# A change to a kernel

A Trainium2 kernel in Tile. Each change is traced through the code before it is run; then its result is given, and at the end why.

## The inputs

From the reference program:

~~~python
kernel_name = 'mk_cond_resid_d2_seqx_r4_e79b26'
~~~

The reference program's inputs, by name, type and shape:

~~~text
x: float32 [2, 1024, 256]
cond_1024: float32 [2, 256]
L0_cond_W_in: float32 [256, 256]
L0_cond_b_in: float32 [256]
L0_cond_Wih0: float32 [768, 256]
L0_cond_Whh0: float32 [768, 256]
L0_cond_bih0: float32 [768]
L0_cond_bhh0: float32 [768]
L0_cond_Wih1: float32 [768, 256]
L0_cond_Whh1: float32 [768, 256]
L0_cond_bih1: float32 [768]
L0_cond_bhh1: float32 [768]
L0_cond_W_out: float32 [256, 256]
L0_cond_b_out: float32 [256]
L0_cond_W_gate: float32 [256, 256]
L0_cond_b_gate: float32 [256]
L1_cond_router_W: float32 [512, 8]
L1_cond_router_bias: float32 [8]
L1_cond_w1: float32 [256, 512]
L1_cond_w3: float32 [256, 512]
L1_cond_w2: float32 [512, 256]
L1_cond_W1e: float32 [8, 256, 256]
L1_cond_W2e: float32 [8, 256, 256]
~~~

## The kernel

This version passes the check below. Parts that the changes do not touch are left out, as marked.

~~~python
from contextlib import ExitStack
import concourse.bass as bass
import concourse.tile as tile
from concourse import mybir
from concourse.masks import make_identity
from concourse._compat import with_exitstack
FP = mybir.dt.float32
BF = mybir.dt.bfloat16
I32 = mybir.dt.int32
F16 = mybir.dt.float16
AF = mybir.ActivationFunctionType
ALU = mybir.AluOpType
AX = mybir.AxisListType
PSUM = bass.MemoryType.PSUM
P = 128
B = 2
T = 1024
D = 256
KD = D // P
N = B * T
HS = 512
KS = HS // P
E = 8
Q = 4
U = D // Q
WIDE = 6 * U + 8
R = P // Q
J = R // B
S = T // J
AHEAD = (64, 44)
LAG = 2
TOL = 2.0**-18
TB = 512
GS = 8
MB = 256
NT = N // P
BIG = 3.0e38
NB = 2 * NT + E - 1
IDS = 8
NW = -(-NB // IDS)
ROWS = 32
EARLY = 2
B_IN, B_OUT, B_GATE, COND, RBIAS = 0, 2, 4, 6, 10
PACKED = 18
@with_exitstack
def gru_moe(ctx, tc, xT, vec, bias, w_in, wih0, whh0, wih1, whh1, w_out, w_gate, router, w1, w3, w2, w1e, w2e, out):
    nc = tc.nc
    const = ctx.enter_context(tc.tile_pool(name="const", bufs=1))
    def weights(src, k, m, name, pool=const):
        t = pool.tile([P, k, m], FP, name=name)
        nc.sync.dma_start(out=t, in_=src.rearrange("(k p) m -> p k m", p=P))
        return t
    def by_sum(ps):
        return ps[:, 0 : 6 * U].rearrange("p (u c) -> p c u", c=6)
    def cols(i):
        return slice(R * i, R * (i + 1))
    vec_sb = const.tile([P, PACKED], FP, name="vec_sb")
    nc.scalar.dma_start(out=vec_sb, in_=vec)
    w_in_sb = weights(w_in, KD, D, "w_in_sb")
    x_sb = const.tile([P, KD, N], FP, name="x_sb")
    xT_v = xT.rearrange("(k p) n -> p k n", p=P)
    def load_x(n0, n):
        nc.sync.dma_start(out=x_sb[:, :, n0 : n0 + n], in_=xT_v[:, :, n0 : n0 + n])
    load_x(0, MB)
    hs1 = const.tile([P, KD, N], FP, name="h1")
    count = const.tile([P, 1], I32, name="count")
    inputs = const.tile([P, S, 4, U], FP, name="inputs")
    room = inputs.rearrange("p s c u -> p s (c u)")
    ident = const.tile([P, P], FP, name="ident")
    make_identity(nc, ident)
    ones = const.tile([P, 1], FP, name="ones")
    nc.vector.memset(ones, 1.0)
    warm = const.tile([P, 1], FP, name="warm")
    nc.scalar.activation(warm, ones, AF.Sigmoid)
    mix_bias = const.tile([P, KD, B], FP, name="mix_bias")
    for k in range(KD):
        nc.vector.tensor_scalar(
            mix_bias[:, k, :],
            vec_sb[:, COND + k * B : COND + (k + 1) * B],
            vec_sb[:, B_IN + k : B_IN + k + 1],
            None,
            ALU.add,
        )
    class Steps:
        def __init__(self, stack, tag, on_pe, rest_of_x):
            def pool(name, **kw):
                return stack.enter_context(tc.tile_pool(name=name + tag, **kw))
            self.gru_only = gru_only = pool("gru_only", bufs=1)
            self.edge = edge = pool("edge", bufs=1)
            self.step_pool = pool("step", bufs=3)
            self.p_step, self.p_work = pool("p_step", bufs=1, space=PSUM), pool("p_work", bufs=4, space=PSUM)
            self.sums, self.rows, self.states, self.starts, self.start_rows = ({} for _ in range(5))
            self.both = [edge.tile([P, 2, 3, U], FP, name=f"both{layer}") for layer in range(2)]
            def load_bias(layer):
                nc.sync.dma_start(out=self.both[layer].rearrange("p i g u -> p (i g u)"), in_=bias[layer])
            load_bias(0)
            wih0_sb = weights(wih0, KD, 3 * D, "wih0_sb", gru_only)
            whh0_sb = weights(whh0, KD, 3 * D, "whh0_sb", gru_only)
            rest_of_x()
            load_bias(1)
            wih1_sb = weights(wih1, KD, 3 * D, "wih1_sb", gru_only)
            whh1_sb = weights(whh1, KD, 3 * D, "whh1_sb", gru_only)
            self.wih, self.whh = (wih0_sb, wih1_sb), (whh0_sb, whh1_sb)
            self.parts, self.sum_bias = {}, {}
            if on_pe:
                self.parted()
            self.mixed_pool = pool("mixed", bufs=2)
        def bank(self, name):
            return self.p_work.tile([P, TB], FP, name=name, tag="work")
        def sum_of_biases(self, layer, less_z=False):
            both = self.both[layer]
            bt = self.sum_bias[layer] = self.gru_only.tile([P, 4, U], FP, name=f"bt{layer}")
            nc.vector.tensor_copy(bt[:, 0, :], both[:, 1, 2, :])
            nc.vector.tensor_tensor(bt[:, 1:3, :], both[:, 0, 0:2, :], both[:, 1, 0:2, :], ALU.add)
            nc.vector.tensor_copy(bt[:, 3, :], both[:, 0, 2, :])
            if less_z:
                nc.vector.tensor_scalar(bt[:, 2, :], bt[:, 2, :], -1.0, None, ALU.mult)
            return bt
        def negate(self, engine, weights_sb, i):
            part = weights_sb.rearrange("p k (q g u) -> p (k q) g u", q=Q, g=3)[:, :, i, :]
            engine.tensor_scalar(part, part, -1.0, None, ALU.mult)
        def parted(self):
            self.picks = self.gru_only.tile([P, Q, R], BF, name="picks")
            nc.gpsimd.memset(self.picks, 0.0)
            for q in range(Q):
                nc.gpsimd.memset(self.picks[32 * q : 32 * q + 3, q, :], 1.0)
            upto = self.gru_only.tile([P, 3], FP, name="upto")
            nc.vector.memset(upto, 0.0)
# ... lines 129 to 131 left out
            only = self.gru_only.tile([P, 3], FP, name="only")
            nc.vector.tensor_copy(only, upto)
            nc.vector.tensor_tensor(only[:, 1:3], upto[:, 1:3], upto[:, 0:2], ALU.subtract)
            for layer in range(2):
                bt = self.sum_of_biases(layer)
                part = self.gru_only.tile([P, 4, U], BF, name=f"part{layer}")
                for i in range(3):
                    rounded = self.edge.tile([P, 4, U], BF, name=f"rounded{layer}{i}")
                    nc.vector.tensor_copy(rounded, bt)
                    if i < 2:
                        rest = self.edge.tile([P, 4, U], FP, name=f"rest{layer}{i}")
                        nc.vector.tensor_tensor(rest, bt, rounded, ALU.subtract)
                        bt = rest
                    if i == 0:
                        nc.vector.tensor_scalar(part, rounded, only[:, 0:1], None, ALU.mult)
                    else:
                        nc.vector.scalar_tensor_tensor(part, rounded, only[:, i : i + 1], part, ALU.mult, ALU.add)
                self.parts[layer] = part
        def mix(self, n0):
            mixed = self.mixed_pool.tile([P, KD, MB], FP, name="mixed")
            def piece(m):
                ps = self.bank("ps_mix")[:, 0:MB]
                def products():
                    for k in range(KD):
                        last = nc.tensor.matmul(
                            out=ps,
                            lhsT=w_in_sb[:, k, m * P : (m + 1) * P],
                            rhs=x_sb[:, k, n0 : n0 + MB],
                            start=(k == 0),
                            stop=(k == KD - 1),
                        )
                    return last
                def rest(b):
                    of = ps.rearrange("p (s b j) -> p s b j", b=B, j=J)
                    to = mixed[:, m, :].rearrange("p (s b j) -> p s b j", b=B, j=J)
                    nc.scalar.activation(to[:, :, b, :], of[:, :, b, :], AF.Tanh, bias=mix_bias[:, m, b : b + 1])
                return products, lambda: rest(0), lambda: rest(1)
            return mixed, [piece(m) for m in range(KD)]
        def times_input(self, layer, out, given, start, given_by_act=False, halves=range(KD)):
            for k in halves:
                for q in range(Q):
                    last = nc.tensor.matmul(
                        out=out[cols(q), :, :],
                        lhsT=given(k),
                        rhs=self.wih[layer][:, k, q * 3 * U : (q + 1) * 3 * U].rearrange("p (g u) -> p g u", g=3),
                        start=start and k == 0,
# ... lines 178 to 180 left out
                    )
            return last
        def begin(self, layer, given):
            ps = self.sums[layer] = self.p_step.tile([P, WIDE], FP, name=f"ps_step{layer}", bufs=2)
            for q in range(Q):
                nc.tensor.matmul(
                    out=by_sum(ps)[cols(q), 0:4, :],
                    lhsT=self.picks[:, q, :],
                    rhs=self.parts[layer],
                    start=True,
                    stop=False,
                    tile_position=(0, 32 * q),
                )
            self.times_input(layer, by_sum(ps)[:, 1:4, :], given, False)
        def add_state(self, layer, given_by_act=False):
            for k in range(KD):
                for q in range(Q):
                    nc.tensor.matmul(
                        out=by_sum(self.sums[layer])[cols(q), 0:3, :],
                        lhsT=self.states[layer][:, k, :],
                        rhs=self.whh[layer][:, k, q * 3 * U : (q + 1) * 3 * U].rearrange("p (g u) -> p g u", g=3),
                        start=False,
                        stop=(k == KD - 1),
                        tile_position=(0, 32 * q),
                        skip_group_check=given_by_act,
                    )
        def finish(self, layer, to):
            ps, h = self.sums[layer], self.rows[layer]
            def new(name, width=U):
                return self.step_pool.tile([P, width], FP, name=f"{name}{layer}")
            a, s, n, zh, zn, row = (new(name) for name in ("a", "s", "n", "zh", "zn", "row"))
            sums = by_sum(ps)
            r, z = new("r"), new("z")
            nc.scalar.activation(r, sums[:, 1, :], AF.Sigmoid)
            nc.scalar.activation(z, sums[:, 2, :], AF.Sigmoid)
            nc.vector.tensor_tensor(a, sums[:, 0, :], r, ALU.mult)
            nc.vector.tensor_tensor(s, a, sums[:, 3, :], ALU.add)
            nc.scalar.activation(n, s, AF.Tanh)
            nc.vector.tensor_tensor(zh, z, h, ALU.mult)
            nc.vector.scalar_tensor_tensor(zn, z, 1.0, n, ALU.subtract, ALU.mult)
            nc.vector.tensor_tensor(row, zh, zn, ALU.subtract)
            nc.vector.transpose(to, row)
            self.rows[layer], self.states[layer] = row, to
        def finish_scanned(self, layer, to, tick, before_n, after_n, between):
            ps, h = self.sums[layer], self.rows[layer]
            sums = by_sum(ps)
            gates = self.gates[layer][tick % 2]
            nc.scalar.activation(gates[:, :, :, 1], sums[:, 1:3, :], AF.Sigmoid)
            s = ps[:, 4 : 4 + 6 * U : 3]
            nc.vector.tensor_tensor_scan(
                s,
                gates[:, 0, :, :].rearrange("p u i -> p (u i)"),
                ps[:, 0 : 6 * U : 3],
                0.0,
                ALU.mult,
                ALU.add,
            )
            n = self.step_pool.tile([P, U, 2], FP, name=f"n{layer}")
            before_n()
            nc.scalar.activation(n[:, :, 0], s[:, 1 : 2 * U : 2], AF.Tanh, scale=-1.0)
            after_n()
            nc.vector.scalar_tensor_tensor(n[:, :, 1], gates[:, 1, :, 1], 1.0, h, ALU.subtract, ALU.mult)
            between()
            row = self.step_pool.tile([P, U, 2], FP, name=f"row{layer}")
            nc.vector.tensor_tensor_scan(
                row.rearrange("p u i -> p (u i)"),
                gates[:, 1, :, :].rearrange("p u i -> p (u i)"),
                n.rearrange("p u i -> p (u i)"),
                0.0,
                ALU.mult,
                ALU.subtract,
            )
            nc.vector.transpose(to, row[:, :, 1])
            self.rows[layer], self.states[layer] = row[:, :, 1], to
    later = {}
    def load_later():
        for name, src, k, m in (
            ("w_gate", w_gate, KD, D),
            ("w_out", w_out, KD, D),
            ("router", router, 2 * KD, E),
            ("w1", w1, KD, HS),
            ("w3", w3, KD, HS),
            ("w2", w2, KS, D),
            ("w1e", w1e, E * KD, D),
            ("w2e", w2e, E * KD, D),
        ):
            later[name] = weights(src, k, m, name + "_sb")
    dram = ctx.enter_context(tc.tile_pool(name="dram", bufs=1, space=bass.MemoryType.DRAM))
    front = Front(tc, const, dram, room, hs1, x_sb, vec_sb, ident, later)
    with ExitStack() as stack:
        g = Steps(stack, "", on_pe=False, rest_of_x=lambda: load_x(MB, TB - MB))
        g.gates = [
            [g.gru_only.tile([P, 2, U, 2], FP, name=f"gates{layer}{i}") for i in range(2)] for layer in range(2)
        ]
        for pair in g.gates:
            for t in pair:
                nc.gpsimd.memset(t, 0.0)
        for n0 in range(TB, N, TB):
            load_x(n0, TB)
        load_later()
        edge = g.edge
        h0_pool = stack.enter_context(tc.tile_pool(name="h0", bufs=4))
        zero_state = g.gru_only.tile([P, KD, R], FP, name="zero_state")
        nc.vector.memset(zero_state, 0.0)
        zero_row = g.gru_only.tile([P, U], FP, name="zero_row")
        nc.vector.memset(zero_row, 0.0)
        of_state = g.sum_of_biases(0, less_z=True)[:, 0, :].unsqueeze(1).to_broadcast([P, MB // R, U])
        def spread(i):
            nc.vector.tensor_copy(inputs[:, i * (MB // R) : (i + 1) * (MB // R), 0, :], of_state)
        spread(0)
        def input_piece(i):
            ps = g.bank("ps_in")[:, 0 : 3 * U].rearrange("p (c u) -> p c u", c=3)
            def products():
                at = i * R % MB
                mixed = mixes[i * R // MB]
                return g.times_input(0, ps, lambda k: mixed[:, k, at : at + R], True)
            def rest():
                nc.vector.tensor_tensor(inputs[:, i, 1:4, :], ps, g.sum_bias[0][:, 1:4, :], ALU.add)
            return products, rest, lambda: None
        banks = [[g.p_step.tile([P, WIDE], FP, name=f"ps_step{layer}{i}") for i in range(2)] for layer in range(2)]
        zeros = g.gru_only.tile([P, 6 * U], BF, name="zeros")
        nc.vector.memset(zeros, 0.0)
        for bank in (banks[0] + banks[1]) * 3:
            for q in range(Q):
                nc.tensor.matmul(
                    out=bank[cols(q), 0 : 6 * U],
                    lhsT=zeros[:, 0:R],
                    rhs=zeros,
                    start=True,
                    stop=True,
                    tile_position=(0, 32 * q),
                )
        def given(layer, name, end):
            t = edge.tile([P, KD, R], FP, name=f"{name}{layer}")
            nc.gpsimd.memset(t, 0.0)
            for b in range(B):
                nc.vector.tensor_copy(t[:, :, b * J + 1 : (b + 1) * J], end[:, :, b * J : (b + 1) * J - 1])
            return t
        def turned(state, name):
            t = edge.tile([P, U], FP, name=name)
            nc.vector.transpose(t, state.rearrange("p k r -> p (k r)"))
            return t
        def fit(layer):
            off = edge.tile([P, KD, R], FP, name=f"off{layer}")
            nc.vector.tensor_tensor(off, given(layer, "end", g.states[layer]), g.starts[layer], ALU.subtract)
            off = turned(off, f"off_row{layer}")
            most = edge.tile([P, 2], FP, name=f"most{layer}")
            nc.vector.tensor_reduce(most[:, 0:1], off, AX.X, ALU.max, apply_absolute_value=True)
            nc.vector.tensor_reduce(most[:, 1:2], g.start_rows[layer], AX.X, ALU.max, apply_absolute_value=True)
            t = edge.tile([P, 1], FP, name=f"fit{layer}")
            nc.vector.scalar_tensor_tensor(t, most[:, 1:2], TOL, most[:, 0:1], ALU.mult, ALU.is_ge)
            return t
        def position(layer, tick):
            return tick - AHEAD[0] - LAG * layer
        def runs(layer, tick):
            return -AHEAD[layer] <= position(layer, tick) < S
        def prepare(layer, tick):
            if runs(layer, tick):
                return nc.scalar.copy(
                    by_sum(banks[layer][tick % 2])[:, 0:4, :],
                    g.sum_bias[1] if layer else inputs[:, position(0, tick) % S, :, :],
                )
        def feed(tick, halves):
            if halves and runs(1, tick):
                fed = h0[tick - LAG]
                return g.times_input(
                    1, by_sum(banks[1][tick % 2])[:, 1:4, :], lambda k: fed[:, k, :], False, True, halves
                )
        def let_wait(ins, copied):
            if ins is not None and copied is not None:
                sync = mybir.DependencyInfo(mybir.DependencyClass.Sync, mybir.DependencyReason.DATA)
                tc.add_manual_dep(ins.ins, copied.ins.name, sync, reason="the next product adds to it")
        fits, h0 = [], {}
        mixes = {}
        def mix_pieces():
            for i, n0 in enumerate(range(0, N, MB)):
                mixes[i], pieces = g.mix(n0)
                yield from pieces
        def input_pieces():
            for i in range(S):
                yield input_piece(i)
        mixing, making = mix_pieces(), input_pieces()
        def take(pieces, n):
            return [p for _, p in zip(range(n), pieces)]
        def work_of(tick):
            return take(in_turn, 1 if runs(1, tick) else 2)
        def do(pieces, part):
            for piece in pieces:
                last = piece[part]()
            return last if pieces else None
        def pieces_in_turn():
            for _ in range(MB // R, S, MB // R):
                for which in (mixing, making, mixing, *[making] * (MB // R - 1)):
                    yield from take(which, 1)
            yield from making
        for piece in take(mixing, 2):
            for part in piece:
                part()
        g.negate(nc.vector, g.wih[0], 1)
        for piece in take(making, 1):
            for part in piece:
                part()
        g.negate(nc.vector, g.whh[0], 2)
        prepare(0, 0)
        for piece in take(making, 1):
            for part in piece:
                part()
        in_turn = pieces_in_turn()
        places = {}
        def place(tick, where, what):
            places.setdefault((tick, where), []).append(what)
        def placed(tick, where):
            last = None
            for what in places.pop((tick, where), ()):
                last = what()
            return last
        def plan(group):
            first = AHEAD[0] + LAG + (group + 1) * GS
            for i, (m, b) in enumerate((m, b) for m in range(KD) for b in range(B)):
                place(first + i, "product", lambda m=m, b=b: front.products(g.bank, group, m, b))
            for i in range(2 * KD):
                m, half = divmod(i, 2)
                place(first + 2 * m + 2, f"scan{half}", lambda m=m, half=half: front.add_x(group, m, half))
            for i in range(2):
                tile = group * GS * R // P + i
                place(first + 5 + i, "product", lambda tile=tile: front.turn(g.bank, tile))
                place(first + 6 + i, "n0", lambda tile=tile: front.keep(tile))
                place(first + 6 + i, "scan0", lambda tile=tile: front.keep_logits(tile))
            place(first + 7, "end", lambda: front.give(group))
        for group in range(S // GS - 1):
            plan(group)
        g.negate(nc.gpsimd, g.wih[1], 1)
        g.negate(nc.gpsimd, g.whh[1], 2)
        with tc.manual_schedule():
            for tick in range(AHEAD[0] + S + LAG):
                now = [layer for layer in range(2) if runs(layer, tick)]
                for layer in now:
                    if layer not in g.states:
                        g.states[layer], g.rows[layer] = zero_state, zero_row
                    elif position(layer, tick) == 0:
                        g.starts[layer] = g.states[layer] = given(layer, "start", g.states[layer])
                        g.start_rows[layer] = g.rows[layer] = turned(g.starts[layer], f"start_row{layer}")
                work = work_of(tick)
                busy = work or (tick, "product") in places
                copied = []
                for layer in now:
                    g.sums[layer] = banks[layer][tick % 2]
                    g.add_state(layer, True)
                    if layer == 0:
                        last = do(work, 0) or placed(tick, "product")
                        if not busy:
                            feed(tick + 1, [0])
                        to = h0[tick] = h0_pool.tile([P, KD, R], FP, name="h0")
                        g.finish_scanned(
                            0,
                            to,
                            tick,
                            lambda: placed(tick, "n0"),
                            lambda: copied.append(prepare(0, tick + 1)),
                            lambda: (do(work if 1 in now else [], 1), placed(tick, "scan0")),
                        )
                    else:
                        last = feed(tick + 1, range(KD) if busy or 0 not in now else [1])
                        if 0 not in now:
                            placed(tick, "product")
                        to = hs1[:, :, cols(position(1, tick) % S)]
                        g.finish_scanned(
                            1,
                            to,
                            tick,
                            lambda: 0 in now or placed(tick, "n0"),
                            lambda: prepare(1, tick + LAG),
                            lambda: (0 in now or placed(tick, "scan0"), placed(tick, "scan1")),
                        )
                if 1 not in now:
                    do(work, 1)
                    if 0 < tick + 1 < N // MB:
                        spread(tick + 1)
                    elif tick + 1 == N // MB:
                        g.sum_of_biases(1, less_z=True)
                    elif tick == 12:
                        front.prepare(g.bank)
                    prepare(1, tick + LAG)
                    last = feed(tick + 1, range(KD)) or last
                do(work, 2)
                placed(tick, "end")
                if copied:
                    let_wait(last, copied[0])
                for layer in now:
                    if position(layer, tick) == S - 1:
                        fits.append(fit(layer))
            front.all_of(g.bank, S // GS - 1)
            assert not places
        nc.vector.tensor_tensor(fits[0], fits[0], fits[1], ALU.mult)
        ps = g.bank("ps_fit")[:, 0:1]
        nc.tensor.matmul(out=ps[0:1, :], lhsT=fits[0], rhs=ones, start=True, stop=True)
        nc.vector.tensor_copy(count[0:1, :], ps[0:1, :])
    moe(tc, "", front, out)
    n_fit = nc.values_load(count[0:1, 0:1], min_val=0, max_val=P)
    with tc.If(n_fit < P):
        with ExitStack() as stack:
            g = Steps(stack, "_turn", on_pe=True, rest_of_x=lambda: load_x(0, N))
            all_mixed = room[:, 0 : KD * N // D, :].rearrange("p (k s) d -> p k (s d)", k=KD)
            for n0 in range(0, N, MB):
                mixed, pieces = g.mix(n0)
                for piece in pieces:
                    for part in piece:
                        part()
                nc.vector.tensor_copy(all_mixed[:, :, n0 : n0 + MB], mixed)
            turn_rows = [g.edge.tile([P, U], FP, name=f"turn_row{layer}") for layer in range(2)]
            turn_states = [g.edge.tile([P, KD, R], FP, name=f"turn_state{layer}") for layer in range(2)]
            column = g.edge.tile([P, KD, R], FP, name="column")
            for t in (*turn_rows, *turn_states, column):
                nc.vector.memset(t, 0.0)
            with tc.For_i(0, T, 1) as t:
# ... lines 496 to 501 left out
                for layer in range(2):
                    g.rows[layer], g.states[layer] = turn_rows[layer], turn_states[layer]
                    g.begin(layer, lambda k: (column, turn_states[0])[layer][:, k, :])
                    g.add_state(layer)
                    g.finish(layer, turn_states[layer])
                    nc.vector.tensor_copy(turn_rows[layer], g.rows[layer])
# ... lines 508 to 510 left out
            for group in range(S // GS):
                front.all_of(g.bank, group)
        moe(tc, "_turn", front, out)
class Front:
    def __init__(self, tc, const, dram, room, h1, x_sb, vec_sb, ident, later):
        self.tc, self.room, self.h1, self.x1, self.vec_sb, self.ident = tc, room, h1, x_sb, vec_sb, ident
        self.later, self.ps = later, {}
        self.gated_out = const.tile([P, B, KD, D], FP, name="gated_out")
        self.gate = const.tile([P, KD, B], FP, name="gate")
        self.cond_b = const.tile([P, KD, P // R, B, J], FP, name="cond_b")
        self.context = const.tile([P, E], FP, name="context")
        self.logits = const.tile([P, NT, E], FP, name="logits")
        self.base = room[:, 0:NT, :]
        self.given = dram.tile([N, D], FP, name="given")
        self.back = dram.tile([NB * P, D], FP, name="back")
    def prepare(self, bank):
        nc, vec_sb, later = self.tc.nc, self.vec_sb, self.later
        ps = bank("ps_gate")
        of_gate = ps[:, 0 : KD * B].rearrange("p (k b) -> p k b", b=B)
        for m in range(KD):
            for k in range(KD):
                nc.tensor.matmul(
                    out=of_gate[:, m, :],
                    lhsT=later["w_gate"][:, k, m * P : (m + 1) * P],
                    rhs=vec_sb[:, COND + k * B : COND + (k + 1) * B],
                    start=(k == 0),
                    stop=(k == KD - 1),
                )
        for m in range(KD):
            nc.scalar.activation(
                self.gate[:, m, :], of_gate[:, m, :], AF.Sigmoid, bias=vec_sb[:, B_GATE + m : B_GATE + m + 1]
            )
        nc.vector.tensor_scalar(self.gate, self.gate, 1.0, None, ALU.add)
        for b in range(B):
            for k in range(KD):
                nc.vector.tensor_scalar(
                    self.gated_out[:, b, k, :], later["w_out"][:, k, :], self.gate[:, k, b : b + 1], None, ALU.mult
                )
        for k in range(KD):
            for b in range(B):
                i = COND + k * B + b
                nc.vector.tensor_copy(
                    self.cond_b[:, k, :, b, :], vec_sb[:, i : i + 1].unsqueeze(2).to_broadcast([P, P // R, J])
                )
        ps = bank("ps_context")[:, 0:E]
        for k in range(KD):
            nc.tensor.matmul(
                out=ps,
                lhsT=self.cond_b[:, k, :, :, :].rearrange("p s b j -> p (s b j)"),
                rhs=later["router"][:, KD + k, :],
                start=(k == 0),
                stop=(k == KD - 1),
            )
        nc.vector.tensor_copy(self.context, ps)
    def tokens(self, group, m, half=None):
        n0, n = group * GS * R, GS * R
        if half is not None:
            n0, n = n0 + half * n // 2, n // 2
        return self.x1[:, m, n0 : n0 + n], self.ps[group, m][:, n0 - group * GS * R : n0 - group * GS * R + n]
    def products(self, bank, group, m, b):
        nc, n = self.tc.nc, GS * R
        if b == 0:
            self.ps[group, m] = bank("ps_x1")[:, 0:n]
        for k in range(KD):
            last = nc.tensor.matmul(
                out=self.ps[group, m].rearrange("p (s b j) -> p s b j", b=B, j=J)[:, :, b, :],
                lhsT=self.gated_out[:, b, k, m * P : (m + 1) * P],
# ... lines 578 to 580 left out
            )
        return last
    def add_x(self, group, m, half=None):
        x, ps = self.tokens(group, m, half)
        self.tc.nc.vector.scalar_tensor_tensor(x, ps, self.vec_sb[:, B_OUT + m : B_OUT + m + 1], x, ALU.add, ALU.add)
    def turn(self, bank, j):
        nc = self.tc.nc
        ps = self.ps[j] = bank("ps_tok")[:, 0 : D + E]
        for k in range(KD):
            nc.tensor.transpose(ps[:, k * P : (k + 1) * P], self.x1[:, k, j * P : (j + 1) * P], self.ident)
        for k in range(KD):
            last = nc.tensor.matmul(
                out=ps[:, D : D + E],
                lhsT=self.x1[:, k, j * P : (j + 1) * P],
                rhs=self.later["router"][:, k, :],
                start=(k == 0),
                stop=(k == KD - 1),
            )
        return last
    def keep(self, j):
        self.tc.nc.scalar.copy(self.base[:, j, :], self.ps[j][:, 0:D])
    def keep_logits(self, j):
        self.tc.nc.vector.tensor_copy(self.logits[:, j, :], self.ps.pop(j)[:, D : D + E])
    def give(self, group):
        n0, n = group * GS * R, GS * R
        self.tc.nc.sync.dma_start(
            out=self.given[n0 : n0 + n, :].rearrange("(j p) d -> p j d", p=P),
            in_=self.base[:, n0 // P : (n0 + n) // P, :],
        )
    def all_of(self, bank, group):
        for m in range(KD):
            for b in range(B):
                self.products(bank, group, m, b)
            self.add_x(group, m)
        tiles = range(group * GS * R // P, (group + 1) * GS * R // P)
        for j in tiles:
            self.turn(bank, j)
        for j in tiles:
            self.keep(j)
            self.keep_logits(j)
        self.give(group)
@with_exitstack
def moe(ctx, tc, tag, front, out):
    nc = tc.nc
    room, h1, x1, vec_sb, ident = front.room, front.h1, front.x1, front.vec_sb, front.ident
    base, given, back, logits, context = front.base, front.given, front.back, front.logits, front.context
    w1_sb, w3_sb, w2_sb, w1e_sb, w2e_sb = (front.later[name] for name in ("w1", "w3", "w2", "w1e", "w2e"))
    def pool(name, **kw):
        return tc.tile_pool(name=name + tag, **kw)
# ... lines 630 to 632 left out
    p_few = ctx.enter_context(pool("p_few", bufs=1, space=PSUM))
    turns = [room[:, i, :] for i in range(NT, NT + ROWS)]
    fetched = [0]
    def row():
        fetched[0] += 1
        return turns[(fetched[0] - 1) % ROWS]
    more = room[:, NT + ROWS : S, :].rearrange("p (m s) d -> p m (s d)", m=KS - KD)
    def hid(m, n):
        return h1[:, m, n] if m < KD else more[:, m - KD, n]
    def bank(name):
        return p_any.tile([P, TB], FP, name=name, tag="bank")
    few = p_few.tile([P, TB], FP, name="few")
# ... lines 645 to 647 left out
    def ramp(name, columns, step, per_partition=0, dtype=FP):
        t = route.tile([P, columns], I32, name=name + "_i")
        nc.gpsimd.iota(t, pattern=[[step, columns]], base=0, channel_multiplier=per_partition)
        f = route.tile([P, columns], dtype, name=name)
        nc.gpsimd.tensor_copy(f, t)
        return f
    lane = ramp("lane", P, 1, dtype=F16)
# ... lines 655 to 657 left out
    before = route.tile([P, P], BF, name="before")
    nc.gpsimd.memset(before, 1.0)
    nc.gpsimd.affine_select(
        out=before, in_=before, compare_op=ALU.is_gt, fill=0.0, base=0, pattern=[[1, P]], channel_multiplier=-1
    )
    every = route.tile([P, P], BF, name="every")
    nc.gpsimd.memset(every, 1.0)
    running = route.tile([P, E, NT], FP, name="running")
    nc.gpsimd.memset(running, 1.0)
    nc.gpsimd.memset(running[:, :, 0:1], 0.0)
    adding = route.tile([P, E], FP, name="adding")
    nc.gpsimd.memset(adding, 1.0)
    power = route.tile([P, IDS], FP, name="power")
    for i in range(IDS):
        nc.gpsimd.memset(power[:, i : i + 1], float(8**i))
    owner = route.tile([P, NW, IDS], FP, name="owner")
    nc.gpsimd.memset(owner, 0.0)
    def rt(name, *shape, dtype=FP):
        return route.tile([P, *(shape or (NT, E))], dtype, name=name)
    def wide(t):
        return t.to_broadcast([P, NT, E])
# ... lines 679 to 691 left out
        place = rt(f"place{i}")
# ... lines 693 to 705 left out
    for to, which in ((ps_all.rearrange("p (e t) -> p e t", e=E), every), (ps_before, before)):
# ... lines 707 to 716 left out
    end = rt("end", E)
# ... lines 718 to 731 left out
    block = rt("block", 2, NT, dtype=I32)
# ... lines 733 to 804 left out
    def shared_hidden(blk):
        n0 = blk * TB
        for m in range(KS):
# ... lines 808 to 817 left out
            sig = wk.tile([P, TB], FP, name="sig")
            nc.scalar.activation(sig, pa, AF.Sigmoid)
            silu = wk.tile([P, TB], FP, name="silu")
# ... lines 821 to 824 left out
    def turned(of, name):
        ps = bank("ps_" + name)[:, 0:D].rearrange("p (k r) -> p k r", k=KD)
        for k in range(KD):
            nc.tensor.transpose(ps[:, k, :], of[:, k * P : (k + 1) * P], ident)
        t = wk.tile([P, KD, P], FP, name=name, bufs=3)
        nc.vector.tensor_copy(t, ps)
        return t
    def product(of, weights_sb, e, name):
        ps = bank("ps_" + name)[:, 0:D]
        for k in range(KD):
            nc.tensor.matmul(
                out=ps,
                lhsT=of[:, k, :],
                rhs=weights_sb[:, bass.ds(e * KD + k, 1), :],
                start=(k == 0),
                stop=(k == KD - 1),
            )
        return ps
# ... lines 843 to 858 left out
    def fetch(i):
        xg = row()
        nc.gpsimd.indirect_dma_start(
            out=xg,
            out_offset=None,
            in_=given[:, :],
            in_offset=bass.IndirectOffsetOnAxis(ap=pick[:, i : i + 1], axis=0),
        )
        xT[i] = turned(xg, "xT")
    def first(i):
        ps = product(xT.pop(i), w1e_sb, owner_of(i), "h")
        he[i] = wk.tile([P, D], FP, name="he", bufs=3)
        nc.scalar.activation(he[i], ps, AF.Gelu)
    def second(i):
        ps = product(hT.pop(i), w2e_sb, owner_of(i), "y")
        y = wk.tile([P, D], FP, name="y", bufs=3)
        nc.scalar.copy(y, ps)
        nc.sync.dma_start(out=back[i * P : (i + 1) * P, :], in_=y)
    def turn(i):
        hT[i] = turned(he.pop(i), "hT")
    for i in range(-3, NB + 1):
        for do, at in ((first, i + 1), (second, i - 1), (turn, i), (fetch, i + 3)):
# ... lines 881 to 884 left out
    for j in range(NT):
        ps = bank("ps_s")[:, 0:D]
# ... lines 887 to 891 left out
        o = wk.tile([P, D], FP, name="o")
# ... lines 893 to 904 left out
def kernel(**inputs):
# ... lines 906 to 909 left out
    def cols(v):
        return v.reshape(-1, P).T
    def quarters(v, order=(0, 1, 2)):
        return v.reshape(-1, 3, Q, U)[:, list(order)].swapaxes(1, 2).reshape(-1, 3 * D)
    def states(v):
        return v.reshape(Q, KD, R, -1).swapaxes(0, 1).reshape(D, -1)
    vec = np.concatenate(
# ... lines 917 to 921 left out
    def wih(i):
        return quarters(a[f"L0_cond_Wih{i}"].T)
    def whh(i):
        return states(quarters(a[f"L0_cond_Whh{i}"].T, (2, 0, 1)))
    bias = np.stack(
        [np.concatenate([quarters(a[f"L0_cond_b{n}{i}"]).reshape(Q, 3 * U) for n in ("ih", "hh")], 1) for i in range(2)]
    )
    given = {
        "xT": a["x"].reshape(B, J, S, D).transpose(3, 2, 0, 1).reshape(D, N),
        "vec": vec,
        "bias": np.repeat(bias, R, axis=1),
        "w_in": a["L0_cond_W_in"].T,
        "wih0": wih(0),
# ... lines 935 to 948 left out
    for name, v in given.items():
        v = np.ascontiguousarray(v)
        arrays[f"in_{name}"] = v
        args.append(nc.dram_tensor(f"in_{name}", v.shape, mybir.dt.from_np(v.dtype), kind="ExternalInput").ap())
    args.append(nc.dram_tensor("out_dram", (N, D), FP, kind="ExternalOutput").ap())
# ... lines 954 to 958 left out
~~~

## The check

Each version is built for the chip and then run in the instruction-level simulator with its race detector on. The run must end, and the outputs must be finite and agree with the reference within bounds. A version can fail by a data race, a semaphore race, a deadlock, NaN or inf, wrong values, a read of memory that it has not written, or a refusal by the build. The simulator fills memory that was never written with NaN and refuses most reads of bytes that still belong to an earlier tile. Tile gives a tile its slot at its first write; tiles of one tag take their slots in the order in which the code first writes them, while other ready work may be reordered; a deadlock over slots is found when the kernel is built. The race detector takes semaphore waits and drains, with what follows from them, as order. Queue order serves between TensorE's matmuls and transposes, except in the row-tile case below; on another engine it does not order a compute instruction's write after an earlier compute instruction's read, whatever the distance. It also counts as data races, when nothing orders them, two engines on one PSUM bank and 32-partition quadrant, reads included; two matmuls from different row tiles of one tiling mode into one bank and quadrant; and two Pool instructions in which different Q7 cores both read or both write the same 16 partitions, the cores being counted from each operand's start partition. A wait on an engine's compute instruction covers its earlier compute instructions. Most reads of SBUF or PSUM bytes last written under another tensor's name are refused, padding included.

## Change 1, to the kernel above

~~~diff
--- before.py
+++ after.py
@@ -93,8 +93,8 @@
             self.both = [edge.tile([P, 2, 3, U], FP, name=f"both{layer}") for layer in range(2)]
             def load_bias(layer):
                 nc.sync.dma_start(out=self.both[layer].rearrange("p i g u -> p (i g u)"), in_=bias[layer])
+            wih0_sb = weights(wih0, KD, 3 * D, "wih0_sb", gru_only)
             load_bias(0)
-            wih0_sb = weights(wih0, KD, 3 * D, "wih0_sb", gru_only)
             whh0_sb = weights(whh0, KD, 3 * D, "whh0_sb", gru_only)
             rest_of_x()
             load_bias(1)
@@ -310,6 +310,9 @@
                     stop=True,
                     tile_position=(0, 32 * q),
                 )
+        ahead = [edge.tile([P, KD, 1 + R], FP, name=f"ahead{layer}") for layer in range(2)]
+        for t in ahead:
+            nc.gpsimd.memset(t, 0.0)
         def given(layer, name, end):
             t = edge.tile([P, KD, R], FP, name=f"{name}{layer}")
             nc.gpsimd.memset(t, 0.0)
@@ -318,12 +321,15 @@
             return t
         def turned(state, name):
             t = edge.tile([P, U], FP, name=name)
-            nc.vector.transpose(t, state.rearrange("p k r -> p (k r)"))
+            nc.vector.transpose(t, state)
             return t
+        def begin_from(layer):
+            nc.vector.memset(ahead[layer][:, :, J : J + 1], 0.0)
+            return ahead[layer][:, :, 0:R]
         def fit(layer):
             off = edge.tile([P, KD, R], FP, name=f"off{layer}")
             nc.vector.tensor_tensor(off, given(layer, "end", g.states[layer]), g.starts[layer], ALU.subtract)
-            off = turned(off, f"off_row{layer}")
+            off = turned(off.rearrange("p k r -> p (k r)"), f"off_row{layer}")
             most = edge.tile([P, 2], FP, name=f"most{layer}")
             nc.vector.tensor_reduce(most[:, 0:1], off, AX.X, ALU.max, apply_absolute_value=True)
             nc.vector.tensor_reduce(most[:, 1:2], g.start_rows[layer], AX.X, ALU.max, apply_absolute_value=True)
@@ -351,10 +357,11 @@
                 sync = mybir.DependencyInfo(mybir.DependencyClass.Sync, mybir.DependencyReason.DATA)
                 tc.add_manual_dep(ins.ins, copied.ins.name, sync, reason="the next product adds to it")
         fits, h0 = [], {}
-        mixes = {}
+        mixes, mixed_pieces = {}, []
         def mix_pieces():
             for i, n0 in enumerate(range(0, N, MB)):
                 mixes[i], pieces = g.mix(n0)
+                mixed_pieces.extend(pieces)
                 yield from pieces
         def input_pieces():
             for i in range(S):
@@ -363,7 +370,16 @@
         def take(pieces, n):
             return [p for _, p in zip(range(n), pieces)]
         def work_of(tick):
-            return take(in_turn, 1 if runs(1, tick) else 2)
+            if runs(1, tick):
+                return take(in_turn, 1)
+            room, pieces = 3 - 2 * ((tick, "product") in places) - ((tick, "end") in places), []
+            while room > 0:
+                new = take(in_turn, 1)
+                if not new:
+                    break
+                pieces += new
+                room -= 2 if new[0] in mixed_pieces else 1
+            return pieces
         def do(pieces, part):
             for piece in pieces:
                 last = piece[part]()
@@ -409,6 +425,13 @@
             place(first + 7, "end", lambda: front.give(group))
         for group in range(S // GS - 1):
             plan(group)
+        for block in range(1, N // MB):
+            place(block - 1, "end", lambda block=block: spread(block))
+        place(N // MB - 1, "end", lambda: g.sum_of_biases(1, less_z=True))
+        for i, (product, end) in enumerate(front.prepare(g.bank)):
+            if product:
+                place(12 + i, "product", product)
+            place(12 + i, "end", end)
         g.negate(nc.gpsimd, g.wih[1], 1)
         g.negate(nc.gpsimd, g.whh[1], 2)
         with tc.manual_schedule():
@@ -418,19 +441,24 @@
                     if layer not in g.states:
                         g.states[layer], g.rows[layer] = zero_state, zero_row
                     elif position(layer, tick) == 0:
-                        g.starts[layer] = g.states[layer] = given(layer, "start", g.states[layer])
+                        g.starts[layer] = g.states[layer] = begin_from(layer)
                         g.start_rows[layer] = g.rows[layer] = turned(g.starts[layer], f"start_row{layer}")
                 work = work_of(tick)
                 busy = work or (tick, "product") in places
                 copied = []
                 for layer in now:
                     g.sums[layer] = banks[layer][tick % 2]
-                    g.add_state(layer, True)
+                    if g.states[layer] is not zero_state:
+                        g.add_state(layer, True)
                     if layer == 0:
-                        last = do(work, 0) or placed(tick, "product")
+                        last = placed(tick, "product")
+                        last = do(work, 0) or last
                         if not busy:
                             feed(tick + 1, [0])
-                        to = h0[tick] = h0_pool.tile([P, KD, R], FP, name="h0")
+                        to = h0_pool.tile([P, KD, R], FP, name="h0")
+                        if position(0, tick) == -1:
+                            to = ahead[0][:, :, 1:]
+                        h0[tick] = to
                         g.finish_scanned(
                             0,
                             to,
@@ -444,6 +472,8 @@
                         if 0 not in now:
                             placed(tick, "product")
                         to = hs1[:, :, cols(position(1, tick) % S)]
+                        if position(1, tick) == -1:
+                            to = ahead[1][:, :, 1:]
                         g.finish_scanned(
                             1,
                             to,
@@ -454,12 +484,6 @@
                         )
                 if 1 not in now:
                     do(work, 1)
-                    if 0 < tick + 1 < N // MB:
-                        spread(tick + 1)
-                    elif tick + 1 == N // MB:
-                        g.sum_of_biases(1, less_z=True)
-                    elif tick == 12:
-                        front.prepare(g.bank)
                     prepare(1, tick + LAG)
                     last = feed(tick + 1, range(KD)) or last
                 do(work, 2)
@@ -524,44 +548,55 @@
         self.given = dram.tile([N, D], FP, name="given")
         self.back = dram.tile([NB * P, D], FP, name="back")
     def prepare(self, bank):
-        nc, vec_sb, later = self.tc.nc, self.vec_sb, self.later
-        ps = bank("ps_gate")
-        of_gate = ps[:, 0 : KD * B].rearrange("p (k b) -> p k b", b=B)
-        for m in range(KD):
-            for k in range(KD):
-                nc.tensor.matmul(
-                    out=of_gate[:, m, :],
-                    lhsT=later["w_gate"][:, k, m * P : (m + 1) * P],
-                    rhs=vec_sb[:, COND + k * B : COND + (k + 1) * B],
-                    start=(k == 0),
-                    stop=(k == KD - 1),
+        nc, vec_sb, later, ps = self.tc.nc, self.vec_sb, self.later, {}
+        def gate_sums():
+            ps["gate"] = bank("ps_gate")[:, 0 : KD * B].rearrange("p (k b) -> p k b", b=B)
+            for m in range(KD):
+                for k in range(KD):
+                    last = nc.tensor.matmul(
+                        out=ps["gate"][:, m, :],
+                        lhsT=later["w_gate"][:, k, m * P : (m + 1) * P],
+                        rhs=vec_sb[:, COND + k * B : COND + (k + 1) * B],
+                        start=(k == 0),
+                        stop=(k == KD - 1),
+                    )
+            return last
+        def gates():
+            for m in range(KD):
+                nc.scalar.activation(
+                    self.gate[:, m, :], ps["gate"][:, m, :], AF.Sigmoid, bias=vec_sb[:, B_GATE + m : B_GATE + m + 1]
                 )
-        for m in range(KD):
-            nc.scalar.activation(
-                self.gate[:, m, :], of_gate[:, m, :], AF.Sigmoid, bias=vec_sb[:, B_GATE + m : B_GATE + m + 1]
-            )
-        nc.vector.tensor_scalar(self.gate, self.gate, 1.0, None, ALU.add)
-        for b in range(B):
+            nc.vector.tensor_scalar(self.gate, self.gate, 1.0, None, ALU.add)
+        def weights(b):
             for k in range(KD):
                 nc.vector.tensor_scalar(
                     self.gated_out[:, b, k, :], later["w_out"][:, k, :], self.gate[:, k, b : b + 1], None, ALU.mult
                 )
-        for k in range(KD):
-            for b in range(B):
-                i = COND + k * B + b
-                nc.vector.tensor_copy(
-                    self.cond_b[:, k, :, b, :], vec_sb[:, i : i + 1].unsqueeze(2).to_broadcast([P, P // R, J])
+        def spread():
+            for k in range(KD):
+                for b in range(B):
+                    i = COND + k * B + b
+                    nc.vector.tensor_copy(
+                        self.cond_b[:, k, :, b, :], vec_sb[:, i : i + 1].unsqueeze(2).to_broadcast([P, P // R, J])
+                    )
+        def context_sums():
+            ps["context"] = bank("ps_context")[:, 0:E]
+            for k in range(KD):
+                last = nc.tensor.matmul(
+                    out=ps["context"],
+                    lhsT=self.cond_b[:, k, :, :, :].rearrange("p s b j -> p (s b j)"),
+                    rhs=later["router"][:, KD + k, :],
+                    start=(k == 0),
+                    stop=(k == KD - 1),
                 )
-        ps = bank("ps_context")[:, 0:E]
-        for k in range(KD):
-            nc.tensor.matmul(
-                out=ps,
-                lhsT=self.cond_b[:, k, :, :, :].rearrange("p s b j -> p (s b j)"),
-                rhs=later["router"][:, KD + k, :],
-                start=(k == 0),
-                stop=(k == KD - 1),
-            )
-        nc.vector.tensor_copy(self.context, ps)
+            return last
+        return (
+            (gate_sums, gates),
+            (None, lambda: weights(0)),
+            (None, lambda: weights(1)),
+            (None, spread),
+            (context_sums, lambda: nc.vector.tensor_copy(self.context, ps["context"])),
+        )
     def tokens(self, group, m, half=None):
         n0, n = group * GS * R, GS * R
         if half is not None:
~~~

### Trace

**Step 1. Inventory, in diff order.**
- `Steps.__init__`: the `wih0_sb` load moves before `load_bias(0)`. Same tiles, same sync queue.
- New `edge` tiles `ahead0` and `ahead1`, [P, 2, 33] fp32, zeroed on Pool.
- `turned` transposes `state` as given. New `begin_from`. `fit` rearranges `off` itself.
- `mixed_pieces` list. `work_of` gets a budget while layer 1 is not running.
- `spread`, `sum_of_biases(1)` and `front.prepare` become entries of `places` under "end" and "product".
- Tick loop: `begin_from` replaces `given(layer, "start", ...)`, `add_state` is skipped for `zero_state`, placed products come before work products, and the state at position -1 goes to `ahead`.
- The trailing `if/elif` block in the `1 not in now` branch is removed.
- `Front.prepare` returns five (product, end) pairs and uses PSUM tag "work".

**Step 2. Load order.** Both transfers write separate tiles, and Tile orders each reader after its own load. `load_bias(0)` is still traced before `sum_of_biases(0)`. This closes with no effect on values.

**Step 3. Do the `ahead` columns match the old `given`?** The old code set t[1..15] = end[0..14] and t[17..31] = end[16..30], with t[0] and t[16] zero. The new code writes `to = ahead[0][:, :, 1:]`, so ahead[c+1] = end[c]. `begin_from` zeroes column J = 16, and column 0 keeps the Pool memset. The slice 0:32 equals the old tile. Growth is 2 x 264 bytes per partition minus the two `start` tiles (2 x 256), so 16 bytes before padding.

**Step 4. Does the zeroing damage another reader?** `h0[63]` is `ahead[0][:, :, 1:]`. The memset at tick 64 clears its state column 15, and `feed(65)`, traced later in tick 64, reads `h0[65 - 2]`. Layer 1 at tick 65 has position 65 - 66 = -1, so its column 15 gets a changed input. That column's result lands in ahead[1] column 16, which `begin_from(1)` zeroes at tick 66. Matmul columns are separate tokens, so no other column sees it. Harmless. `hs1` columns of step 63 are now first written at position 63, and nothing in the printed lines reads them sooner.

**Step 5. Transposes.** `nc.vector.transpose(to, row[:, :, 1])` already writes a [P, 2, 32] view with a long step when `to` is a slice of `hs1`. A step of 33 has the same form. In `turned` the three-dimensional view is now the input, with output [P, 64]: each 32x32 block is the inverse of the forward one. Both are SBUF fp32 on VectorE. Whether the builder minds the shape pair is not shown, and nothing printed forbids it.

**Step 6. Skipping `add_state` on zero.** At tick 0 `prepare(0, 0)` has copied slots 0:4 of `banks[0][0]`. `finish_scanned` reads slots 1:3 and the step-3 slice, which is slots 0 and 3, all written by that copy. At tick 22 layer 1 has `prepare(1, 22)` from tick 20 and `feed(22)` from tick 21. The `stop` argument of `times_input` is left out. The Trainium skill's PSUM page says `last_mm` has no observable effect, so the sums do not depend on it.

**Step 7. Does the new budget deliver inputs in time?** Before the loop `take(making, 1)` runs twice, so `inputs[:, 0]` and `inputs[:, 1]` hold slots 1:4. `spread(0)` writes only slot 0 of steps 0..7.

The deadline: inside tick t, `lambda: copied.append(prepare(0, tick + 1))` copies `inputs[:, position(0, t+1) % S]`. For t = 1 the position is 2 - 64 = -62, and -62 % 64 = 2. With layer 1 not running, `do(work, 1)` comes after the whole layer loop. So step 2 must be made in tick 0.

The old code at tick 0: `take(in_turn, 2)` gives mixing then making, and the second is input piece 2. It met the deadline exactly.

The new code at tick 0: `place(block - 1, "end", ...)` with block 1 puts (0, "end") in `places`. (0, "product") is absent. So room = 3 - 0 - 1 = 2. The first piece of `in_turn` comes from `mixing`. It was put in `mixed_pieces` by `extend` before the yield, so it costs 2. Room is 0 and the loop stops. `inputs[:, 2, 1:4, :]` stays unwritten.

Tick 1: (1, "end") holds `spread(2)`, so room = 2. Input piece 2 is taken (room 1), then the second mixing piece (room -1). The products of piece 2 are issued by `do(work, 0)`, but its write `nc.vector.tensor_tensor(inputs[:, i, 1:4, :], ...)` belongs to part 1, traced after both calls in `finish_scanned`. Between them `nc.scalar.copy` for tick 2 reads `inputs[:, 2, :, :]`, slots 0..3.

**Step 8. Can anything order the write first?** Tile takes dependencies from traced order, so the later write is made to wait for the earlier read as a write-after-read. `manual_schedule` keeps the traced order. `let_wait` ties the last product to the copy, which pushes piece 2's result still later. No other line writes slots 1:4 of step 2, since `inputs` is a `const` tile filled only by `spread` and `rest`, and `room` views are used far later. The read is of never-written bytes on every schedule.

**Step 9. A second instance.** At tick 2 (2, "end") is present, so room = 2 and pieces 3 and 4 are taken. `prepare(0, 3)` in that tick reads step 3 before piece 3's write. At tick 3, pieces 5 and 6 follow while step 4 is already made, so the schedule catches up there. Steps 2 and 3 are both read early.

**Step 10. The remaining places.** `front.prepare` runs at ticks 12..16: `gate_sums` then `gates` in tick 12, weights in 13 and 14, `spread` in 15, context in 16. Each reader follows its writer. At tick 12 room = 3 - 2 - 1 = 0, so no work is taken; the "work" tag sees at most one placed bank beside the pieces' banks, and each is read in the same tick. All entries have ticks that occur, so `assert not places` is not disturbed by them. `sum_of_biases(1)` at the end of tick 7 precedes `prepare(1, 22)` at tick 20.

**Step 11. Weighing.** The column shift and the skipped zero product hold. The certain fault is the budget at tick 0: the ACT copy traced in tick 1 reads `inputs[:, 2, 1:4, :]` before any write. With memory filled by NaN, the contents would also spread through layer 0's sums. The read itself comes first, so the forecast is a read of unwritten memory, with NaN as the nearest alternative label.

Verdict before the run: it reads memory that it has not written, or goes out of bounds (chance of passing: 3 in 100).

### Result

The version read memory that it had not written, or went out of bounds.

~~~text
RuntimeError: Attempt to read data for sbuf tensor inputs_66 (id: 11) accessed memory that's partially uninitialized
~~~

## Trying a fix

Step 7 found this: `inputs_66` is the `inputs` tile, partially uninitialized in slots 1:4 of steps 2 and 3. A repair must let ticks 0 and 1 each afford one mixing and one input piece, cost 3; moving their "end" entries later keeps the budget rule.

~~~diff
--- before.py
+++ after.py
@@ -427,6 +427,6 @@
             plan(group)
         for block in range(1, N // MB):
-            place(block - 1, "end", lambda block=block: spread(block))
-        place(N // MB - 1, "end", lambda: g.sum_of_biases(1, less_z=True))
+            place(block + 1, "end", lambda block=block: spread(block))
+        place(N // MB + 1, "end", lambda: g.sum_of_biases(1, less_z=True))
         for i, (product, end) in enumerate(front.prepare(g.bank)):
             if product:
~~~

Step s must be made by tick s - 2. Now tick 0 makes step 2, tick 1 step 3, tick 4 step 9, tick 11 step 18, tick 21 step 33 and tick 56 step 63. `spread(1)` at tick 2 precedes its use at tick 7, and the bias sum at tick 9 precedes tick 20. At most three work banks are used per tick. The reversed transpose shapes remain an untested risk in the simulator. Chance of passing: 85 in 100.

The patched version passed the check.

The passing run confirms the patched program as a whole; it was not run on a chip. The patch cures the fault and keeps the "end" charge, but gives up the early ticks of the spreads and the bias sum. Ticks 0 and 1 still have no slack. "in slots 1:4 of steps 2 and 3" comes from the code: the message names no slot or step. "must let" is too strong: making more input pieces before the loop would also do.

## Why change 1 failed

The rule comes from the message and the stated check: bytes never written may as a rule not be read by an ACT copy. Before the change, a fixed two pieces per tick until layer 1 ran, whatever else was due, put each input piece's write at least a tick ahead of its first copy.

On a chip (not run) the copy would load stale bytes into warm-up steps. They may forget finite garbage; a NaN would make `fit` fail and start the `tc.If` fallback, so harm to the output is unclear.

The trace in hindsight. The forecast was right, and step 7 decided it: room 2 at tick 0, spent on one mixing piece, against the copy of step 2 in tick 1. Step 9's count for step 3 recounts correctly, and the patched version lacks that fault too.

Step 8 is false where it says `let_wait` "pushes piece 2's result still later". In tick 1 `work` is piece 2, then a mixing piece; `do` returns the last one's product and `feed` returns None, so `last` belongs to the mixing piece, traced after piece 2's products. Step 7's "both calls in `finish_scanned`" is also wrong in its count: layer 1 first runs at tick 22, so tick 1 makes one `finish_scanned` call, and that call runs three callbacks; the order it draws, copy before write, holds.

That `manual_schedule` keeps the traced order was a guess. Step 6 touched the left-out `stop` of `times_input`. Step 5 left open whether the builder minds the transpose's shape pair; the patched version kept that pair and passed, so the build and the simulator both accept it.

To carry over. When a fixed number of work pieces per tick becomes a cost budget, run the first ticks by hand and compare the tick in which each piece's write is traced with the tick whose prefetch reads it; a passing schedule may have no slack at tick 0.
